# A change to a kernel

A Trainium2 kernel in raw Bass. Each change is traced through the code before it is run; then its result is given, and at the end why.

## The inputs

From the reference program:

~~~python
kernel_name = 'mk_pixart_seq_d1_seqx_r2_338e10'
~~~

The reference program's inputs, by name, type and shape:

~~~text
x: float32 [1, 4096, 512]
ctx_1024: float32 [1, 3202, 512]
cond_1024: float32 [1, 512]
L0_xcond_Wq: float32 [512, 512]
L0_xcond_bq: float32 [512]
L0_xcond_Wkv: float32 [512, 1024]
L0_xcond_bkv: float32 [1024]
L0_xcond_Wp: float32 [512, 512]
L0_xcond_bp: float32 [512]
L0_xcond_Wss_q: float32 [512, 1024]
L0_xcond_bss_q: float32 [1024]
L0_xcond_Wss_kv: float32 [512, 1024]
L0_xcond_bss_kv: float32 [1024]
~~~

## The kernel

This version passes the check below. Parts that the changes do not touch are left out, as marked.

~~~python
from contextlib import ExitStack
import concourse.bass as bass
from concourse import mybir
P = 128
F32 = mybir.dt.float32
I32 = mybir.dt.int32
ALU = mybir.AluOpType
ACT = mybir.ActivationFunctionType
AX_X = mybir.AxisListType.X
AX_XY = mybir.AxisListType.XY
RMAX = bass.bass_isa.ReduceOp.max
ds = bass.ds
# ... lines 13 to 16 left out
def cross_attention(nc, x, ctx, cond, Wq, bq, Wkv, bkv, Wp, bp, Wss_q, bss_q, Wss_kv, bss_kv, out):
    _, LQ, H = x.shape
    LKV = ctx.shape[1]
    DH = H // NH
    FT = H // P
    HG = P // DH
    NG = NH // HG
    QB = 512
    HB = QB // 2
    NB = LQ // QB
    TPB = QB // P
# ... lines 28 to 31 left out
    KB = -(-LKV // QB)
# ... lines 33 to 40 left out
    x2, ctx2, out2 = x[0], ctx[0], out[0]
# ... lines 42 to 46 left out
    h_dram = nc.dram_tensor("x_normal", [LQ, H], F32).ap()
    r_dram = nc.dram_tensor("l_recip", [NH, LQ], F32).ap()
# ... lines 49 to 59 left out
    def rows_of(h):
        return slice(h * DH, (h + 1) * DH)
    def halves_of(half):
        return slice(half * HB, (half + 1) * HB)
    def attention():
        with ExitStack() as st:
            def sb(name, shape, dt=F32):
                return st.enter_context(nc.sbuf_tensor(name, shape, dt))
            def sem(name):
                return st.enter_context(nc.semaphore(name))
            W = FT * QB
            wq = sb("wq", [P, FT, H])
            wp = sb("wp", [P, NG, H])
            qs = sb("qs", [P, NG, QB])
            xt = sb("xt", [P, FT, QB])
            xin = sb("xin", [P, TPB, H])
            ks = sb("ks", [P, NT * P])
            vg = sb("vg", [P, NT, P])
            kt = sb("kt", [P, NG, DH])
# ... lines 79 to 84 stand in the diff
            bss_b = sb("bss_b", [P, 2, HB])
            ss_row = sb("ss_row", [P, 2, HB])
            o_mid = bss_b[:, :, :].rearrange("p a b -> p (a b)")
            ident = sb("ident", [P, P])
# ... lines 89 to 96 left out
            silu_w = sb("silu_w", [P, FT, DH])
            stats = sb("stats", [P, TPB, 6])
            aggr = sb("aggr", [P, TPB, 2])
            var_eps = sb("var_eps", [P, TPB])
            rstd = sb("rstd", [P, TPB])
# ... lines 102 to 117 left out
            o_all = sb("o_all", [P, NG, QB])
            arena = sb("arena", [P, 14 * W])
            def part(i):
                return arena[:, i * W:(i + 1) * W]
            pt = [part(i).rearrange("p (h q) -> p h q", h=HG) for i in range(PR)]
            acc = [part(5 + i).rearrange("p (h q) -> p h q", h=HG) for i in range(2)]
            odd = [part(i).rearrange("p (h q) -> p h q", h=HG) for i in (7, 12)]
# ... lines 125 to 131 stand in the diff
            wss_q = arena[:, 4 * W:6 * W].rearrange("p (t n) -> p t n", t=FT)
            ct = [part(6 + i).rearrange("p (t q) -> p t q", t=FT) for i in range(2)]
            xs = [part(2 + i).rearrange("p (j f) -> p j f", j=TPB) for i in range(4)]
# ... lines 135 to 140 stand in the diff
            cond_in = sem("cond_in")
            bss_in = [sem(f"bss_in{i}") for i in range(2)]
# ... lines 143 to 147 left out
            wq_in = sem("wq_in")
# ... lines 149 to 151 left out
            x_in = sem("x_in")
            stat_step = sem("stat_step")
            rstd_ready = sem("rstd_ready")
            h_ready = sem("h_ready")
            t_ready = sem("t_ready")
            xt_ready = sem("xt_ready")
            kq_done = sem("kq_done")
            kq_taken = sem("kq_taken")
            v_done = sem("v_done")
            v_taken = sem("v_taken")
# ... lines 162 to 175 left out
            job_done = sem("job_done")
            job_taken = sem("job_taken")
# ... lines 178 to 185 left out
            r_in = sem("r_in")
# ... lines 187 to 196 stand in the diff
            part_done = sem("part_done")
            range_step = sem("range_step")
            flag_sum = sem("flag_sum")
# ... lines 200 to 224 stand in the diff
                    for g in range(NG):
                        u = NG * b + g
                        if g == 0:
# ... lines 228 to 239 stand in the diff
                            if b > 0:
# ... lines 241 to 249 left out
            JOBS = schedule()
# ... lines 251 to 254 left out
            def side_bank(u):
                return 7 - u % 2
# ... lines 257 to 585 left out
            with nc.Block() as block:
                @block.sync
                def _(sp):
                    def load_ctx(c):
                        if c >= 2:
                            sp.wait_ge(t_ready, FT * (seq_of(c - 2) + 1))
                        full = 1 if c == KB - 1 else TPB
                        sp.dma_start(cin[c % 2][:, 0:full, :], ctx2[c * QB:c * QB + full * P, :]
# ... lines 594 to 609 stand in the diff
                        if use > 0:
                            sp.wait_ge(xs_out[i], 16 * use)
                        sp.dma_start(xs[i], x2[b * QB:(b + 1) * QB, :].rearrange("(j p) f -> p j f", p=P)
                                     ).then_inc(xs_in[i], 16)
                    def store_stage(b):
                        i, use = stage(b)
                        sp.wait_ge(xs_ready[i], use + 1)
                        sp.dma_start(h_dram[b * QB:(b + 1) * QB, :].rearrange("(j p) f -> p j f", p=P), xs[i]
                                     ).then_inc(xs_out[i], 16)
                    def store_k(c):
                        n = QB if c < KB - 1 else LT
                        sp.wait_ge(kq_taken, kq_before(seq_of(c)) + FT)
                        sp.dma_start(k_dram[:, c * QB:c * QB + n].rearrange("(t p) q -> p t q", p=P),
                                     k_st[c % 2][:, :, 0:n]).then_inc(k_out[c % 2], 16)
                    def store_v(c):
                        full = TPB if c < KB - 1 else 1
                        sp.wait_ge(v_taken, v_before(seq_of(c)) + (TPB if c < KB - 1 else 2))
                        sp.dma_start(v_dram[c * QB:c * QB + full * P, :].rearrange("(j p) f -> p j f", p=P),
                                     v_st[c % 2][:, 0:full, :]).then_inc(v_out[c % 2], 16)
                        if c == KB - 1:
# ... lines 630 to 641 left out
                    def stored(c):
                        for par in range(2):
                            n = (c + 2 - par) // 2
                            sp.wait_ge(k_out[par], 16 * n)
                            sp.wait_ge(v_out[par], 16 * (n + (HG if c == KB - 1 and par == c % 2 else 0)))
                    def store_q(b, m):
# ... lines 648 to 654 stand in the diff
                        sp.wait_ge(job_taken, JOB["l", u] + 1)
                        sp.dma_start(l_dram[g * HG:(g + 1) * HG, b * QB:(b + 1) * QB],
                                     l_sb[0:P:DH, :]).then_inc(l_out, 16)
# ... lines 658 to 690 left out
                    def load_r(b, heads):
# ... lines 692 to 695 left out
                        for h in range(HG):
                            src = r_dram[0:heads, b * QB:(b + 1) * QB].rearrange("(g j) q -> j g q", j=HG)[h:h + 1, :, :]
# ... lines 698 to 710 stand in the diff
# ... lines 711 to 715 left out
                    for half in range(2):
                        sp.dma_start(wkv[:, :, half * H:(half + 1) * H],
                                     Wkv[:, half * H:(half + 1) * H].rearrange("(t p) n -> p t n", p=P)
# ... lines 719 to 735 stand in the diff
                        store_q(0, m)
                    for c in range(2, KB):
                        if c + 2 < KB:
                            load_ctx(c + 2)
# ... lines 740 to 768 stand in the diff
                    for b in range(NB):
                        for g in range(NG):
                            u = NG * b + g
# ... lines 772 to 779 stand in the diff
# ... lines 780 to 797 left out
# ... lines 798 to 809 stand in the diff
# ... lines 810 to 851 left out
                def _(pe):
                    def modulation_rows(w, n):
# ... lines 854 to 864 stand in the diff
                        for i in range(2):
# ... lines 866 to 874 stand in the diff
                                pe.wait_ge(xt_ready, FT * (s - 1) + f + 1)
# ... lines 876 to 879 left out
                    def keys_or_queries(s, m):
# ... lines 881 to 885 left out
                        if m == 0:
# ... lines 887 to 893 stand in the diff
                            if m == 0:
                                pe.wait_ge(xt_ready, FT * s + k + 1)
                            mm = nc.tensor.matmul(bank[:, 4 + 2 * (n % 2), 0:width], w[:, k, m * P:(m + 1) * P],
                                                  src[:, k, 0:width], start=(k == 0), stop=(k == FT - 1))
# ... lines 898 to 904 stand in the diff
# ... lines 905 to 931 left out
                    for s in range(N_SEQ):
                        kind, c = SEQ[s]
                        for i in range(FT):
# ... lines 935 to 937 left out
                            if kind == "c" and (c < KB - 1 or i == 0):
# ... lines 939 to 944 stand in the diff
# ... lines 945 to 949 left out
                    def scores(u, t):
                        g = u % NG
                        n = items(u) + 2 * t
                        if u == 0 and t == 0:
                            pe.wait_ge(xt_ready, FT * N_SEQ)
                            pe.wait_ge(kq_taken, KQ_JOBS)
# ... lines 956 to 962 stand in the diff
# ... lines 963 to 982 left out
                    def free(job):
                        if JOB[job] > 0:
                            pe.wait_ge(job_taken, JOB[job])
                        else:
# ... lines 987 to 998 stand in the diff
                    def denominators(u, of, half):
# ... lines 1000 to 1002 left out
                        for h in range(HG):
                            mm = nc.tensor.matmul(bank[rows_of(h), side_bank(u), halves_of(half)], ones[:, :],
                                                  acc[of % 2][:, h, halves_of(half)], start=True, stop=True,
# ... lines 1006 to 1021 stand in the diff
# ... lines 1022 to 1042 left out
                    def first_side(u, b, t):
                        if b > 0:
# ... lines 1045 to 1050 left out
                            if 16 <= t < 20:
# ... lines 1052 to 1060 stand in the diff
                            if 1 <= t < 5:
# ... lines 1062 to 1119 left out
                def _(act):
                    act.wait_ge(cond_in, 16)
# ... lines 1122 to 1133 stand in the diff
                    def modulate(s):
                        kind, c = SEQ[s]
# ... lines 1136 to 1148 stand in the diff
                        width = LT if kind == "c" and c == KB - 1 else QB
                        act.wait_ge(kq_done, n + 1)
# ... lines 1151 to 1161 left out
                    for s in range(N_SEQ):
                        for i in range(FT):
# ... lines 1164 to 1169 stand in the diff
                            act.wait_ge(consts, 6)
# ... lines 1171 to 1179 left out
                    def weights(u, t):
                        b, g = divmod(u, NG)
                        act.wait_ge(s_ready, items(u) + 2 * t + 1)
                        if NT * u + t - PR >= 0:
# ... lines 1184 to 1186 left out
                            else:
# ... lines 1188 to 1194 stand in the diff
                            if pair == 1:
                                act.wait_ge(s_ready, n + 1)
                            nc.scalar.activation(pt[t % PR][:, 2 * pair:2 * pair + 2, :], bank[:, first:first + 2, :],
                                                 ACT.Exp, scale=SCALE, bias=shift[:, g:g + 1]).then_inc(e_done, 1)
                    def finished(job):
                        act.wait_ge(job_done, DONE[job] + 1)
# ... lines 1201 to 1207 stand in the diff
                        if of > 0:
                            act.wait_ge(l_out, 16 * of)
                        nc.scalar.activation(l_sb[:, :], bank[:, side_bank(u), :], ACT.Copy).then_inc(job_taken, 1)
                    def take_tail(u, b):
                        finished(("p", b))
                        if b > 0:
# ... lines 1214 to 1224 stand in the diff
                            act.wait_ge(y_out[j], 16 * b)
# ... lines 1226 to 1234 left out
                    for u in range(UNITS):
                        b, g = divmod(u, NG)
                        for t in range(NT):
# ... lines 1238 to 1240 left out
                            if g == 0:
                                if b > 0 and t == 5:
                                    take_queries(u, b, 3, 0)
                                if b > 0 and t == 7:
# ... lines 1245 to 1256 stand in the diff
                                    take_output(u, b - 1, 0, 1)
# ... lines 1258 to 1276 left out
                def _(dve):
# ... lines 1278 to 1292 left out
                    def deviation(tiles, n):
# ... lines 1294 to 1296 left out
                        for j in tiles:
                            i = nc.vector.bn_aggr(aggr[:, j, :], stats[:, j, :])
# ... lines 1299 to 1306 stand in the diff
                        src = xin if kind == "x" else cin[c % 2]
# ... lines 1308 to 1313 left out
                        statistics(src, tiles, n)
# ... lines 1315 to 1339 stand in the diff
                    def modulation(w, n):
                        dve.wait_ge(v_done, n + 1)
# ... lines 1342 to 1353 stand in the diff
                        if c == KB - 1:
# ... lines 1355 to 1375 left out
                    take_values(1)
# ... lines 1377 to 1397 stand in the diff
                        if b > 0:
# ... lines 1399 to 1419 left out
                    def divide(b, groups):
                        dve.wait_ge(r_in, 16 * HG * (b + 1))
                        dve.wait_ge(tail_added, TAIL * (NG * b + groups))
                        if b > 0:
                            dve.wait_ge(job_done, DONE[y_last(b - 1, TPB - 1)] + 1)
                        for k in range(groups):
# ... lines 1426 to 1451 stand in the diff
                        if b > 0 and g == 1 and t == 17:
                            add_residual(b - 1, 1)
                        if b == NB - 1 and g == NG - 1:
                            if t == 10:
# ... lines 1456 to 1462 stand in the diff
# ... lines 1463 to 1511 left out
# ... lines 1512 to 1518 stand in the diff
# ... lines 1519 to 1523 left out
def kernel(**inputs):
# ... lines 1525 to 1530 left out
    for name in _INS:
        a = _np.ascontiguousarray(inputs[name])
        arrays[f"in_{name}_dram"] = a
        args.append(nc.dram_tensor(f"in_{name}_dram", a.shape, _mybir.dt.from_np(a.dtype), kind="ExternalInput").ap())
    shape = tuple(inputs['x'].shape)
    args.append(nc.dram_tensor("out_dram", shape, _mybir.dt.float32, kind="ExternalOutput").ap())
# ... lines 1537 to 1539 left out
~~~

## The check

Each version is built for the chip and then run in the instruction-level simulator with its race detector on. The run must end, and the outputs must be finite and agree with the reference within bounds. A version can fail by a data race, a semaphore race, a deadlock, NaN or inf, wrong values, a read of memory that it has not written, or a refusal by the build. The simulator fills memory that was never written with NaN and refuses most reads of bytes that still belong to an earlier tile.

## Change 1, to the kernel above

~~~diff
--- before.py
+++ after.py
@@ -79,6 +79,7 @@
             vt = sb("vt", [P, NG, TAIL])
             mod = sb("mod", [P, 2, 2 * FT])
             bq_c = sb("bq_c", [P, FT])
+            bq_in = sb("bq_in", [P, FT])
             bk_c = sb("bk_c", [P, FT])
             bv_b = sb("bv_b", [P, H])
             bp_b = sb("bp_b", [P, H])
@@ -125,7 +126,7 @@
             acc2 = odd[0]
             on = part(8).rearrange("p (g q) -> p g q", g=NG)
             r_b = part(9).rearrange("p (g q) -> p g q", g=NG)
-            xy = part(10).rearrange("p (j f) -> p j f", j=TPB)
+            xy = [part(i).rearrange("p (j f) -> p j f", j=TPB) for i in (10, 13)]
             y_sb = part(11).rearrange("p (j f) -> p j f", j=TPB)
             wkv = arena[:, 0:2 * W].rearrange("p (t n) -> p t n", t=FT)
             wss_kv = arena[:, 2 * W:4 * W].rearrange("p (t n) -> p t n", t=FT)
@@ -135,6 +136,8 @@
             cin = [part(8 + i).rearrange("p (j f) -> p j f", j=TPB) for i in range(2)]
             k_st = [part(10 + i).rearrange("p (t q) -> p t q", t=FT) for i in range(2)]
             v_st = [part(12 + i).rearrange("p (j f) -> p j f", j=TPB) for i in range(2)]
+            x_quarters = xin[:, :, :].rearrange("p j f -> p (j f)").rearrange("p (k t f) -> p k t f", t=FT, f=DH)
+            x_turned = xt[:, :, :].rearrange("p t (k q) -> p k t q", q=DH)
             bank = st.enter_context(nc.psum_tensor("bank", [P, 8, 512], F32))
             consts = sem("consts")
             fills = sem("fills")
@@ -187,10 +190,10 @@
             on_ready = sem("on_ready")
             xy_in = sem("xy_in")
             xy_ready = sem("xy_ready")
-            xl_in = sem("xl_in")
             y_added = sem("y_added")
             y_out = [sem(f"y_out{j}") for j in range(TPB)]
-            x_ready = sem("x_ready")
+            turned = sem("turned")
+            wq_scaled = sem("wq_scaled")
             xs_in = [sem(f"xs_in{i}") for i in range(4)]
             xs_ready = [sem(f"xs_ready{i}") for i in range(4)]
             xs_out = [sem(f"xs_out{i}") for i in range(4)]
@@ -200,25 +203,37 @@
             SEQ = [("c", 0), ("c", 1), ("x", 0)] + [("c", c) for c in range(2, KB)]
             N_SEQ = len(SEQ)
             SAMPLE_AFTER = 2
-            NORMS = [("s", 0), ("s", 1), ("s", 2), ("s", 3), ("s", 4), ("x", 2), ("s", 5), ("x", 3), ("s", 6), ("x", 4), ("x", 5),
-                     ("s", 7), ("x", 6), ("x", 7), ("x", 1)]
+            NORMS = [("s", 0), ("s", 1), ("s", 2), ("s", 3), ("s", 4), ("x", 1), ("s", 5), ("x", 2), ("s", 6), ("x", 3), ("x", 4),
+                     ("s", 7), ("x", 5), ("x", 6), ("x", 7)]
             NORM = {item: n for n, item in enumerate(NORMS)}
+            def mod_cols(row, c):
+                half = row[:, c // 2 * H:(c // 2 + 1) * H].rearrange("p (r t f) -> p t r f", r=HG, t=FT)
+                return half[:, 2 * (c % 2):2 * (c % 2) + 2, :, :]
             def stage(b):
-                return (b - 2) % 4, (b - 2) // 4
+                return (b - 1) % 4, (b - 1) // 4
             def seq_of(c):
                 return c if c < 2 else c + 1
             def kq_before(s):
                 return FT * s
             def v_before(s):
                 kind, c = SEQ[s]
-                done = 2 + (2 if s >= 1 else 0)
+                done = 2 + (2 if s >= 1 else 0) + (1 if s >= 2 else 0)
                 for k, n in SEQ[:s]:
                     if k == "c":
                         done += TPB
                 return done
             KQ_JOBS = FT * N_SEQ
-            V_JOBS = 2 + 2 + TPB * (KB - 1) + 2
+            V_JOBS = 2 + 2 + 1 + TPB * (KB - 1) + 2
+            BIAS_JOB = v_before(1) + 2
+            def v_job(s, j):
+                return v_before(s) + j + (1 if s == 1 and j >= 2 else 0)
             OUT_CUTS = (0, 176, 344, QB)
+            def q_parts(m):
+                return 3 if m == NG - 1 else 2
+            def q_cols(m, i):
+                return slice(OUT_CUTS[i], OUT_CUTS[i + 1]) if m == NG - 1 else halves_of(i)
+            def q_last(b, m):
+                return "q", b, m, q_parts(m) - 1
             def schedule():
                 jobs = []
                 for b in range(NB):
@@ -228,12 +243,8 @@
                             if b > 0:
                                 jobs.append(("q", b, 3, 0))
                                 jobs.append(("l", u - 1))
-                                jobs.append(("q", b, 3, 1))
-                            if b + 1 < NB:
-                                jobs.append(("x", b + 1, 0))
+                                jobs.extend(("q", b, 3, i) for i in range(1, q_parts(3)))
                             jobs.append(("p", b))
-                            if b + 1 < NB:
-                                jobs.extend(("x", b + 1, f) for f in range(1, FT))
                             if b > 0:
                                 jobs.extend(("y", b - 1, 0, i) for i in range(2))
                         else:
@@ -594,16 +605,17 @@
                                      .rearrange("(j p) f -> p j f", p=P)).then_inc(c_in[c % 2], 16)
                         if c == KB - 1:
                             sp.dma_start(cin[c % 2][0:TAIL, 1, :], ctx2[NT * P:LKV, :]).then_inc(c_in[c % 2], 16)
-                    def load_x(b):
+                    def load_quarters(b):
+                        i, use = stage(b)
                         if b == 1:
-                            sp.wait_ge(t_ready, FT * (2 + 1))
-                        elif b >= 2:
-                            i, use = stage(b)
-                            sp.wait_ge(job_done, DONE["x", b - 1, FT - 1] + 1)
-                            sp.wait_ge(xs_out[i], 16 * (use + 1))
-                        src = x2 if b < 2 else h_dram
-                        sp.dma_start(xin[:, :, :], src[b * QB:(b + 1) * QB, :].rearrange("(j p) f -> p j f", p=P)
-                                     ).then_inc(x_in, 16)
+                            sp.wait_ge(h_ready, 3)
+                        else:
+                            sp.wait_ge(turned, b - 1)
+                        sp.wait_ge(xs_out[i], 16 * (use + 1))
+                        for r in range(HG):
+                            src = h_dram[b * QB:(b + 1) * QB, r * P:(r + 1) * P]
+                            sp.dma_start(xin[rows_of(r), :, :].rearrange("p j f -> p (j f)").rearrange("p (k f) -> p k f", f=P),
+                                         src.rearrange("(k p) f -> p k f", p=DH)).then_inc(x_in, 16)
                     def load_stage(b):
                         i, use = stage(b)
                         sp.wait_ge(v_done, 1 if i < 2 else v_before(1) - 1)
@@ -648,7 +660,7 @@
                         if b == 0:
                             sp.wait_ge(kq_taken, kq_before(2) + m + 1)
                         else:
-                            sp.wait_ge(job_taken, JOB["q", b, m, 1] + 1)
+                            sp.wait_ge(job_taken, JOB[q_last(b, m)] + 1)
                         sp.dma_start(q_dram[m * P:(m + 1) * P, b * QB:(b + 1) * QB], qs[:, m, :]).then_inc(q_out[m], 16)
                     def store_l(u):
                         b, g = divmod(u, NG)
@@ -698,13 +710,10 @@
                             sp.dma_start(r_b[rows_of(h), 0:groups, :],
                                          src.broadcast_to([DH, groups, QB])).then_inc(r_in, 16)
                     def load_xy(b):
-                        if b == NB - 1:
-                            sp.wait_ge(job_done, DONE["x", b, FT - 1] + 1)
-                        elif b > 0:
-                            sp.wait_ge(y_added, TPB * b)
-                        dst = xin if b == NB - 1 else xy
-                        sp.dma_start(dst[:, :, :], x2[b * QB:(b + 1) * QB, :].rearrange("(j p) f -> p j f", p=P)
-                                     ).then_inc(xl_in if b == NB - 1 else xy_in, 16)
+                        if b > 1:
+                            sp.wait_ge(y_added, TPB * (b - 1))
+                        sp.dma_start(xy[b % 2][:, :, :], x2[b * QB:(b + 1) * QB, :].rearrange("(j p) f -> p j f", p=P)
+                                     ).then_inc(xy_in, 16)
                     def store_y(b, j):
                         sp.wait_ge(y_added, TPB * b + j + 1)
                         sp.dma_start(out2[b * QB + j * P:b * QB + (j + 1) * P, :], y_sb[:, j, :]).then_inc(y_out[j], 16)
@@ -719,17 +728,18 @@
                                      ).then_inc(wkv_in[half], 16)
                     load_ctx(1)
                     sp.dma_start(wss_q, Wss_q.rearrange("(t p) n -> p t n", p=P)).then_inc(wss_in[0], 16)
-                    load_x(0)
-                    sp.dma_start(wq[:, :, :], Wq.rearrange("(t p) n -> p t n", p=P)).then_inc(wq_in, 16)
+                    sp.dma_start(xin[:, :, :], x2[0:QB, :].rearrange("(j p) f -> p j f", p=P)).then_inc(x_in, 16)
+                    for r in range(HG):
+                        sp.dma_start(wq[rows_of(r), :, :], Wq[r * P:(r + 1) * P, :].rearrange("(t p) n -> p t n", p=DH)
+                                     ).then_inc(wq_in, 16)
                     load_ctx(2)
                     sp.dma_start(wp[:, :, :], Wp.rearrange("(g p) n -> p g n", p=P)).then_inc(wp_in, 16)
                     sp.dma_start(bp_b[:, :], bp.rearrange("(a n) -> a n", a=1).broadcast_to([P, H])).then_inc(bp_in, 16)
                     load_ctx(3)
                     store_k(0)
                     store_v(0)
-                    load_x(1)
+                    load_stage(1)
                     load_stage(2)
-                    load_stage(3)
                     store_k(1)
                     store_v(1)
                     for m in range(NG):
@@ -740,29 +750,32 @@
                         store_k(c)
                         store_v(c)
                         if c == 2:
-                            store_stage(2)
+                            store_stage(1)
+                            load_stage(3)
                             load_stage(4)
-                            load_stage(5)
                             stored(1)
                             load_kv(0, 0)
                         if c == 3:
-                            store_stage(3)
-                            load_stage(6)
+                            store_stage(2)
+                            load_stage(5)
                             stored(2)
                             load_kv(0, 1)
+                            load_stage(6)
+                        if c == 4:
+                            store_stage(3)
+                            store_stage(4)
                             load_stage(7)
-                        if c == 4:
-                            store_stage(4)
-                            store_stage(5)
                             stored(3)
                             load_kv(0, 2)
                         if c == 5:
+                            store_stage(5)
                             store_stage(6)
-                            store_stage(7)
                             stored(4)
                             load_kv(0, 3)
+                    store_stage(7)
                     stored(KB - 1)
                     load_kv(0, 4)
+                    load_quarters(1)
                     for k in range(TAIL):
                         sp.dma_start(vt[:, :, k], v_dram[NT * P + k, :].rearrange("(g p) -> p g", p=P),
                                      allow_slow_non_contiguous=True).then_inc(vt_in, 16)
@@ -772,8 +785,6 @@
                             more = u + 1 < UNITS
                             if u > 0:
                                 load_kv(u, NC - 1)
-                            if g == 0 and b > 0:
-                                load_xy(b - 1)
                             if more:
                                 load_kv(u + 1, 0)
                             if g == 1 and b > 0:
@@ -798,12 +809,12 @@
                             if more:
                                 load_kv(u + 1, 2)
                             load_tail(u)
-                            if g == 0 and b + 2 < NB:
-                                load_x(b + 2)
+                            if g == 1:
+                                load_xy(b)
+                            if g == 1 and b + 2 < NB:
+                                load_quarters(b + 2)
                             if g > 0 and b > 0:
                                 store_y(b - 1, g)
-                            if g == 0 and b == NB - 1:
-                                load_xy(b)
                             if more:
                                 load_kv(u + 1, 3)
                             if g > 0 and b + 1 < NB:
@@ -854,11 +865,14 @@
                         pe.wait_ge(wss_in[w], 16)
                         if n > 1:
                             pe.wait_ge(v_taken, n - 1)
-                        src = wss_kv if w == 1 else wss_q
                         for k in range(FT):
                             for c in range(HG):
-                                mm = nc.tensor.matmul(bank[rows_of(c), 5 + 2 * (n % 2), 0:HB], silu_w[:, k, :],
-                                                      src[:, k, c * HB:(c + 1) * HB], start=(k == 0), stop=(k == FT - 1))
+                                out = bank[rows_of(c), 5 + 2 * (n % 2), 0:HB]
+                                src = wss_kv[:, k, c * HB:(c + 1) * HB]
+                                if w == 0:
+                                    out = out.rearrange("p (t r f) -> p t r f", t=2, r=HG)
+                                    src = mod_cols(wss_q[:, k, :], c)
+                                mm = nc.tensor.matmul(out, silu_w[:, k, :], src, start=(k == 0), stop=(k == FT - 1))
                         mm.then_inc(v_done, 1)
                     def modulation_columns(w, n):
                         pe.wait_ge(v_taken, n)
@@ -866,9 +880,17 @@
                             mm = nc.tensor.matmul(bank[:, 5 + 2 * (n % 2), i:2 * FT:2], ss_row[:, w, i * P:(i + 1) * P],
                                                   ident[:, 0:P:DH], start=True, stop=True)
                         mm.then_inc(v_done, 1)
+                    def query_bias():
+                        pe.wait_ge(wq_in, 16 * HG)
+                        pe.wait_ge(v_taken, BIAS_JOB - 1)
+                        for m in range(NG):
+                            for k in range(FT):
+                                mm = nc.tensor.matmul(bank[:, 5 + 2 * (BIAS_JOB % 2), m:m + 1], wq[:, k, m * P:(m + 1) * P],
+                                                      mod[:, 0, FT + k:FT + k + 1], start=(k == 0), stop=(k == FT - 1))
+                        mm.then_inc(v_done, 1)
                     def transposes(s):
                         kind, c = SEQ[s]
-                        src = xin if kind == "x" else cin[c % 2]
+                        src = o_all if kind == "x" else cin[c % 2]
                         pe.wait_ge(h_ready, s + 1)
                         for f in range(FT):
                             if s > 0:
@@ -887,7 +909,7 @@
                             if s == 0:
                                 pe.wait_ge(wkv_in[0], 16)
                             if kind == "x":
-                                pe.wait_ge(wq_in, 16)
+                                pe.wait_ge(wq_scaled, 1)
                         if n >= 2:
                             pe.wait_ge(kq_taken, n - 1)
                         for k in range(FT):
@@ -898,7 +920,7 @@
                         mm.then_inc(kq_done, 1)
                     def values(s, j):
                         c = SEQ[s][1]
-                        n = v_before(s) + j
+                        n = v_job(s, j)
                         if s == 0 and j == 0:
                             pe.wait_ge(wkv_in[1], 16)
                         pe.wait_ge(v_taken, n - 1)
@@ -939,6 +961,8 @@
                                 values(s, i)
                             if kind == "c" and c == KB - 1 and i == 1:
                                 value_tail(s)
+                            if s == 1 and i == 1:
+                                query_bias()
                             if i == 1 and s + 1 < N_SEQ:
                                 if s == SAMPLE_AFTER + 1:
                                     pe.wait_ge(sample_max, NG)
@@ -956,7 +980,7 @@
                         if u == 0 and t == 1:
                             pe.wait_ge(v_taken, V_JOBS)
                         if t == 0 and u >= NG:
-                            pe.wait_ge(job_taken, JOB["q", u // NG, g, 1] + 1)
+                            pe.wait_ge(job_taken, JOB[q_last(u // NG, g)] + 1)
                         if t % CT == 0:
                             pe.wait_ge(k_in[t // CT], 32 * (u + 1))
                         for pair in range(2):
@@ -987,12 +1011,15 @@
                             pe.wait_ge(v_taken, V_JOBS)
                     def project_queries(u, b, m, half, k):
                         job = ("q", b, m, half)
+                        cols = q_cols(m, half)
                         if k == 0:
                             free(job)
+                        if k == 0 and m == 0 and half == 0:
+                            pe.wait_ge(turned, b)
                         for c in range(HG):
                             col = m * P + c * DH
-                            mm = nc.tensor.matmul(bank[rows_of(c), side_bank(u), halves_of(half)], wq[:, k, col:col + DH],
-                                                  xt[:, k, halves_of(half)], start=(k == 0), stop=(k == FT - 1),
+                            mm = nc.tensor.matmul(bank[rows_of(c), side_bank(u), cols], wq[:, k, col:col + DH],
+                                                  xt[:, k, cols], start=(k == 0), stop=(k == FT - 1),
                                                   skip_group_check=True)
                         if k == FT - 1:
                             mm.then_inc(job_done, 1)
@@ -1006,16 +1033,6 @@
                                                   skip_group_check=True)
                         if half == 1:
                             mm.then_inc(job_done, 1)
-                    def turn_queries(u, b, f):
-                        free(("x", b, f))
-                        if f == 0 and b == 1:
-                            pe.wait_ge(x_ready, 1)
-                        if f == 0 and b > 1:
-                            pe.wait_ge(x_in, 16 * (b + 1))
-                        for j in range(TPB):
-                            mm = nc.tensor.transpose(bank[:, side_bank(u), j * P:(j + 1) * P],
-                                                     xin[:, j, f * P:(f + 1) * P], ident[:, :])
-                        mm.then_inc(job_done, 1)
                     def tail_scores(u, b):
                         free(("p", b))
                         if b == 0:
@@ -1052,9 +1069,9 @@
                                 output(u, b - 1, 0, 0, t - 16)
                             if 20 <= t < 24:
                                 output(u, b - 1, 0, 1, t - 20)
-                        if b + 1 < NB and t in (11, 13, 14, 15):
-                            turn_queries(u, b + 1, max(t - 12, 0))
-                        if t == 12:
+                        if b > 0 and 11 <= t < 15:
+                            project_queries(u, b, 3, 2, t - 11)
+                        if t == 15:
                             tail_scores(u, b)
                     def later_side(u, b, g, t):
                         if b > 0:
@@ -1122,12 +1139,18 @@
                     nc.scalar.activation(silu_e[:, :], cond_c[:, :], ACT.Exp, scale=-1.0).then_inc(silu_step, 1)
                     for w, bias in ((1, bss_kv), (0, bss_q)):
                         for c in range(HG):
-                            act.dma_start(bss_b[rows_of(c), w, :],
-                                          bias[c * HB:(c + 1) * HB].rearrange("(a n) -> a n", a=1)
-                                          .broadcast_to([DH, HB])).then_inc(bss_in[w], 16)
+                            row = bias.rearrange("(a n) -> a n", a=1)
+                            if w == 1:
+                                act.dma_start(bss_b[rows_of(c), w, :], row[:, c * HB:(c + 1) * HB].broadcast_to([DH, HB])
+                                              ).then_inc(bss_in[w], 16)
+                            else:
+                                for t in range(2):
+                                    act.dma_start(bss_b[rows_of(c), w, t * P:(t + 1) * P].rearrange("p (r f) -> p r f", r=HG),
+                                                  mod_cols(row, c)[:, t, :, :].broadcast_to([DH, HG, DH])
+                                                  ).then_inc(bss_in[w], 16)
                     act.dma_start(bk_c[:, :], bkv[0:H].rearrange("(t p) -> p t", p=P),
                                   allow_slow_non_contiguous=True).then_inc(bias_in, 16)
-                    act.dma_start(bq_c[:, :], bq.rearrange("(t p) -> p t", p=P),
+                    act.dma_start(bq_in[:, :], bq.rearrange("(t p) -> p t", p=P),
                                   allow_slow_non_contiguous=True).then_inc(bias_in, 16)
                     act.dma_start(bv_b[:, :], bkv[H:2 * H].rearrange("(a n) -> a n", a=1)
                                   .broadcast_to([P, H])).then_inc(bias_in, 16)
@@ -1136,13 +1159,21 @@
                         w = 1 if kind == "c" else 0
                         dst = xt if kind == "x" else ct[c % 2]
                         width = QB if c < KB - 1 else 2 * P
-                        if s == 0 or kind == "x":
-                            act.wait_ge(v_taken, 2 if w == 1 else v_before(1))
+                        if s == 0:
+                            act.wait_ge(v_taken, 2)
                         for f in range(FT):
                             act.wait_ge(t_ready, FT * s + f + 1)
+                            if kind == "x":
+                                nc.scalar.activation(dst[:, f, :], bank[:, f, :], ACT.Copy).then_inc(xt_ready, 1)
+                                continue
                             nc.scalar.activation(dst[:, f, 0:width], bank[:, f, 0:width], ACT.Identity,
                                                  scale=mod[:, w, f:f + 1],
                                                  bias=mod[:, w, FT + f:FT + f + 1]).then_inc(xt_ready, 1)
+                    def scale_queries():
+                        act.wait_ge(v_done, BIAS_JOB + 1)
+                        for k in range(FT):
+                            i = nc.scalar.activation(wq[:, k, :], wq[:, k, :], ACT.Copy, scale=mod[:, 0, k:k + 1])
+                        i.then_inc(wq_scaled, 1)
                     def take_keys_or_queries(s, m):
                         kind, c = SEQ[s]
                         n = kq_before(s) + m
@@ -1164,6 +1195,8 @@
                             take_keys_or_queries(s, i)
                             if i == 1 and s + 1 < N_SEQ:
                                 modulate(s + 1)
+                            if s == 1 and i == 2:
+                                scale_queries()
                         if s == 5:
                             act.wait_ge(group_max, 1)
                             nc.scalar.activation(shift[:, :], g_max[:, :], ACT.Copy, scale=-SCALE).then_inc(shift_ready, 1)
@@ -1188,7 +1221,7 @@
                                 act.wait_ge(p_added, added(u) + add_of(t - PR))
                         if u == 0 and t == 2:
                             for i in range(3):
-                                act.wait_ge(xs_out[i], 32 if i < 2 else 16)
+                                act.wait_ge(xs_out[i], 32)
                         for pair in range(2):
                             n = items(u) + 2 * t + pair
                             first = 2 * (n % RING)
@@ -1201,7 +1234,7 @@
                     def take_queries(u, b, m, half):
                         finished(("q", b, m, half))
                         act.wait_ge(q_out[m], 16 * b)
-                        nc.scalar.activation(qs[:, m, halves_of(half)], bank[:, side_bank(u), halves_of(half)],
+                        nc.scalar.activation(qs[:, m, q_cols(m, half)], bank[:, side_bank(u), q_cols(m, half)],
                                              ACT.Identity, bias=bq_c[:, m:m + 1]).then_inc(job_taken, 1)
                     def take_denominators(u, of):
                         finished(("l", of))
@@ -1214,11 +1247,6 @@
                             act.wait_ge(pt_out, 16 * NG * b)
                         nc.scalar.activation(p_tail[:, :], bank[:, side_bank(u), :], ACT.Exp, scale=SCALE,
                                              bias=shift_t[:, :]).then_inc(job_taken, 1)
-                    def modulate_queries(u, b, f):
-                        finished(("x", b, f))
-                        nc.scalar.activation(xt[:, f, :], bank[:, side_bank(u), :], ACT.Identity,
-                                             scale=mod[:, 0, f:f + 1], bias=mod[:, 0, FT + f:FT + f + 1]
-                                             ).then_inc(job_taken, 1)
                     def take_output(u, b, j, i):
                         finished(("y", b, j, i))
                         if b > 0:
@@ -1245,12 +1273,10 @@
                                     take_denominators(u, u - 1)
                                 if b > 0 and t == 11:
                                     take_queries(u, b, 3, 1)
-                                if b + 1 < NB and t == 12:
-                                    modulate_queries(u, b + 1, 0)
-                                if t == 13:
+                                if b > 0 and t == 15:
+                                    take_queries(u, b, 3, 2)
+                                if t == 16:
                                     take_tail(u, b)
-                                if b + 1 < NB and 14 <= t < 17:
-                                    modulate_queries(u, b + 1, t - 13)
                                 if b > 0 and t == 20:
                                     take_output(u, b - 1, 0, 0)
                                 if b > 0 and t == 24:
@@ -1299,8 +1325,12 @@
                         i.then_inc(stat_step, 1)
                         dve.wait_ge(stat_step, 3 * n + 2)
                         nc.vector.tensor_scalar_add(var_eps[:, :], aggr[:, :, 1], EPS).then_inc(stat_step, 1)
-                    def normalise(src, j):
-                        return nc.vector.tensor_scalar(src[:, j, :], src[:, j, :], aggr[:, j, 0:1], rstd[:, j:j + 1],
+                    def normalise(src, j, dst):
+                        to, rows = dst[:, j, :], src[:, j, :]
+                        if dst is o_all:
+                            to = to.rearrange("p (t r f) -> p r t f", t=FT, r=HG)
+                            rows = rows.rearrange("p (r t f) -> p r t f", t=FT, r=HG)
+                        return nc.vector.tensor_scalar(to, rows, aggr[:, j, 0:1], rstd[:, j:j + 1],
                                                        ALU.subtract, ALU.mult)
                     def prepare(s):
                         kind, c = SEQ[s]
@@ -1315,25 +1345,21 @@
                         deviation(tiles, n)
                         dve.wait_ge(rstd_ready, n + 1)
                         for j in tiles:
-                            i = normalise(src, j)
+                            i = normalise(src, j, o_all if kind == "x" else src)
                         i.then_inc(h_ready, 1)
                     def prepare_rows(b):
                         n = NORM["x", b]
-                        if b == 1:
-                            dve.wait_ge(x_in, 32)
-                            src, ready = xin, x_ready
-                        else:
-                            i, use = stage(b)
-                            dve.wait_ge(xs_in[i], 16 * (use + 1))
-                            src, ready = xs[i], xs_ready[i]
+                        i, use = stage(b)
+                        dve.wait_ge(xs_in[i], 16 * (use + 1))
+                        src, ready = xs[i], xs_ready[i]
                         statistics(src, range(TPB), n)
                         deviation(range(TPB), n)
                         dve.wait_ge(rstd_ready, n + 1)
                         for j in range(TPB):
-                            i = normalise(src, j)
+                            i = normalise(src, j, src)
                         i.then_inc(ready, 1)
                     def modulation_row(w, n):
-                        dve.wait_ge(bss_in[w], 16 * HG)
+                        dve.wait_ge(bss_in[w], 16 * HG * (2 - w))
                         dve.wait_ge(v_done, n + 1)
                         nc.vector.tensor_tensor(ss_row[:, w, :], bank[:, 5 + 2 * (n % 2), 0:HB], bss_b[:, w, :], ALU.add
                                                 ).then_inc(v_taken, 1)
@@ -1342,12 +1368,18 @@
                         src = bank[:, 5 + 2 * (n % 2), 0:2 * FT]
                         nc.vector.tensor_scalar_add(mod[:, w, 0:FT], src[:, 0:FT], 1.0)
                         nc.vector.tensor_copy(mod[:, w, FT:2 * FT], src[:, FT:2 * FT]).then_inc(v_taken, 1)
+                    def query_bias():
+                        dve.wait_ge(v_done, BIAS_JOB + 1)
+                        nc.vector.tensor_tensor(bq_c[:, :], bank[:, 5 + 2 * (BIAS_JOB % 2), 0:NG], bq_in[:, :], ALU.add
+                                                ).then_inc(v_taken, 1)
                     def take_values(s):
                         c = SEQ[s][1]
                         if c >= 2:
                             dve.wait_ge(v_out[c % 2], 16 * (c // 2))
                         for j in range(TPB if c < KB - 1 else 1):
-                            n = v_before(s) + j
+                            n = v_job(s, j)
+                            if n == BIAS_JOB + 1:
+                                query_bias()
                             dve.wait_ge(v_done, n + 1)
                             nc.vector.tensor_tensor(v_st[c % 2][:, j, :], bank[:, 5 + 2 * (n % 2), :], bv_b[:, :],
                                                     ALU.add).then_inc(v_taken, 1)
@@ -1377,21 +1409,21 @@
                     prepare(3)
                     prepare(4)
                     sample_maxima()
-                    prepare_rows(2)
+                    prepare_rows(1)
                     for s in range(3, N_SEQ):
                         take_values(s)
                         if s + 2 < N_SEQ:
                             prepare(s + 2)
                         if s == 3:
+                            prepare_rows(2)
+                        if s == 4:
                             prepare_rows(3)
-                        if s == 4:
                             prepare_rows(4)
+                        if s == 5:
                             prepare_rows(5)
-                        if s == 5:
                             prepare_rows(6)
+                        if s == 6:
                             prepare_rows(7)
-                        if s == 6:
-                            prepare_rows(1)
                     def invert(b, heads):
                         rows = slice(0, heads * P // NH)
                         dve.wait_ge(l_in, 16 * (1 + TAIL) * (b + 1))
@@ -1426,26 +1458,30 @@
                             nc.vector.tensor_tensor(on[:, k, :], o_all[:, k, :], r_b[:, k, :], ALU.mult
                                                     ).then_inc(on_ready, 1)
                     def add_bias(b):
-                        if b == NB - 1:
-                            dve.wait_ge(xl_in, 16)
-                        else:
-                            dve.wait_ge(xy_in, 16 * (b + 1))
+                        dve.wait_ge(xy_in, 16 * (b + 1))
                         dve.wait_ge(bp_in, 16)
-                        rows = xin if b == NB - 1 else xy
+                        rows = xy[b % 2]
                         nc.vector.tensor_tensor(rows[:, :, :], rows[:, :, :], bp_b[:, :].unsqueeze(1).broadcast_to([P, TPB, H]),
                                                 ALU.add).then_inc(xy_ready, 1)
                     def add_residual(b, j):
                         dve.wait_ge(job_taken, JOB[y_last(b, j)] + 1)
                         dve.wait_ge(xy_ready, b + 1)
-                        nc.vector.tensor_tensor(y_sb[:, j, :], y_sb[:, j, :], xy[:, j, :], ALU.add).then_inc(y_added, 1)
+                        nc.vector.tensor_tensor(y_sb[:, j, :], y_sb[:, j, :], xy[b % 2][:, j, :], ALU.add).then_inc(y_added, 1)
+                    def turn_queries(b):
+                        dve.wait_ge(x_in, 16 + 16 * HG * b)
+                        if b == 1:
+                            dve.wait_ge(kq_done, kq_before(3))
+                        else:
+                            dve.wait_ge(job_done, DONE[q_last(b - 1, NG - 1)] + 1)
+                        nc.vector.transpose(x_turned, x_quarters).then_inc(turned, 1)
                     def first_side(b, t):
+                        if b + 1 < NB and t == 18:
+                            turn_queries(b + 1)
                         if b > 0:
                             if t == 10:
                                 invert(b - 1, NH)
                             if t == 14:
                                 divide(b - 1, NG)
-                            if t == 20:
-                                add_bias(b - 1)
                     def later_side(b, g, t):
                         if b > 0 and t == (3 if g == 1 else 17):
                             add_residual(b - 1, 0 if g == 1 else g)
@@ -1456,7 +1492,7 @@
                                 invert(b, NH - HG)
                             if t == 15:
                                 divide(b, NG - 1)
-                        if b == NB - 1 and g == 2 and t == 10:
+                        if g == 2 and t == 10:
                             add_bias(b)
                     for u in range(UNITS):
                         b, g = divmod(u, NG)
@@ -1512,7 +1548,7 @@
                     nc.vector.tensor_tensor(l_ok[:, 2:3], l_ok[:, 0:1], l_ok[:, 1:2], ALU.mult).then_inc(range_step, 1)
                     for j in range(TPB):
                         dve.wait_ge(part_done, j + 1)
-                        nc.vector.tensor_tensor(y_sb[:, j, :], bank[:, j, :], xin[:, j, :], ALU.add).then_inc(y_added, 1)
+                        nc.vector.tensor_tensor(y_sb[:, j, :], bank[:, j, :], xy[(NB - 1) % 2][:, j, :], ALU.add).then_inc(y_added, 1)
                     dve.wait_ge(flag_sum, 1)
                     nc.vector.tensor_scalar(flag[:, :], bank[0:1, 7, 0:1], P - 0.5, None, ALU.is_lt).then_inc(flag_ready, 1)
                     with again(dve):
~~~

### Trace

1. Hunks in order.
- New SBUF tensor `bq_in` [P, FT].
- `xy` becomes two slots, arena parts 10 and 13.
- Views `x_quarters` of `xin` and `x_turned` of `xt`.
- Semaphores `xl_in`, `x_ready` go; `turned`, `wq_scaled` come.
- `NORMS`, `stage`, `v_before`, `V_JOBS`, `BIAS_JOB`, `v_job`, `q_parts`, `q_cols`, `q_last`, `mod_cols`; the "x" jobs leave `schedule`.
- SP: `load_quarters` replaces `load_x`; `load_xy`, `wq` loads, stage loads and stores reordered.
- PE: permuted `modulation_rows`, new `query_bias`, `transposes` from `o_all`, `values` by `v_job`, three-part last query, `turn_queries` removed.
- ACT: permuted `bss_q` loads, plain copy into `xt`, `scale_queries`, `take_queries` by `q_cols`.
- DVE: `normalise` with destination, `query_bias`, `turn_queries` by 32×32 transpose, `add_bias` moved.

2. Feature permutation. With H=512, DH=32, HG=FT=NG=4, `wq[rows_of(r), t]` holds Wq row 128r+32t+p at partition 32r+p. For the first block, `normalise` writes `o_all` in (t r f) order from (r t f), so the PE transpose of chunk t puts feature 128r+32t+f on partition 32r+f. These agree. For later blocks, `load_quarters` puts token 32k+p, features 128r.. on partition 32r+p. `x_quarters` and `x_turned` are both [128, 16, 4, 32]. The Trainium skill's VectorE page says the transpose works on independent 32×32 blocks, so `xt[32r+f, t, 32k+q]` receives token 32k+q, feature 128r+32t+f. This also agrees.

3. Modulation. `mod_cols(row, c)` gives t in {2(c%2), 2(c%2)+1}, ordered (t r f), so columns i·128+32r+f hold the feature of t=2(c%2)+i. `modulation_columns` sends row 32c, slice i, to column 2c+i. Columns 0..3 are scale and 4..7 shift, permuted like `wq`. The bias takes 4·2=8 DMAs, or 128 increments, and the wait is `16 * HG * (2 - w)`=128 for w=0 and 64 for w=1. Closed.

4. Folding the modulation. `query_bias` forms Wq^T·shift from unscaled `wq`. ACT then scales `wq` only after `act.wait_ge(v_done, BIAS_JOB + 1)`, and PE reads scaled `wq` after `wq_scaled` ≥ 1. `bq_in` is loaded by ACT under `bias_in`, and the new name is read by the DVE add. The wait on `bias_in` is not among the printed lines; the counter and load count are unchanged. Open on that wait only.

5. Numbering of v jobs. `v_before(0)`=2 and `v_before(1)`=2+2+4=8. `BIAS_JOB`=10. For s=1 `v_job` gives j=0→8, j=1→9, j=2→11, j=3→12. `v_before(2)`=2+2+1+8=13. So sequence 1 now holds five jobs, 8 to 12. PE issues the bias after i=1, between jobs 9 and 11. DVE runs `query_bias()` when n==11, also between them. Banks: job 10 is on bank 5, last used by job 8, and `v_taken` ≥ 9 covers that. Job 11 is on bank 7 and waits `v_taken` ≥ 10, covering job 9. The producing and taking sides agree.

6. Who else counts `v_taken`? `store_v` is outside every SP hunk (the hunks end at old line 609 and resume at 648), so it still reads `sp.wait_ge(v_taken, v_before(seq_of(c)) + (TPB if c < KB - 1 else 2))`. For c=0 that is 2+4=6, so jobs 0..5 are taken: right. For c=1 it is 8+4=12, so jobs 0..11 are taken. Job 12 is `values(1, 3)`, whose DVE write goes to `v_st[1][:, 3, :]`. Before the change that write was job 11 and 12 was enough. Now 13 is needed. For c=2, `v_before(3)`=13, jobs 13..16, threshold 17: right. Only c=1 is one short.

7. Does anything else order the store after job 12? SP's sequence before `store_v(1)` is `load_ctx(3)` (`t_ready` ≥ 8), `store_k(0)`, `store_v(0)`, `load_stage(1)` and `load_stage(2)` (`v_done` ≥ 1, since their slots are 0 and 1), then `store_k(1)` with `kq_taken` ≥ kq_before(1)+4=8. That last count is raised by ACT after `keys_or_queries(1, 3)`. ACT's added wait in `scale_queries` is `v_done` ≥ 11, which is job 10. Even had PE issued the values of i=3 before its keys, `kq_taken` is an ACT counter and says nothing of the DVE addition. DVE's own `v_taken` increment for job 12 signals that write, and it carries the count from 12 to 13, past the threshold.

8. Overlap of bytes. The DMA source is `v_st[c % 2][:, 0:full, :]` with full=TPB=4 for c=1, so it reads all four j slices of part 13, j=3 included. DVE's `tensor_tensor(v_st[c % 2][:, j, :], ...)` with j=3 writes the same bytes. The read and the write are unordered. Could the read instead meet memory never written? Possibly, because j=3 of part 13 has no earlier printed writer. However, by then PE has finished the keys of i=3, so job 12 is close behind, and the missing order exists on every schedule whichever comes first.

9. Is `xy[1]` on part 13 a second conflict? `load_xy(1)` is issued in unit 5, after SP passed `stored(KB - 1)`, so `v_st[1]` has been read out. Reuse of a slot waits `y_added` ≥ 4(b-1), which covers `add_residual(b-2, 3)`. Closed.

10. `load_quarters(b)`. For b=1 it waits `h_ready` ≥ 3, after the last read of `xin` by the first normalise; later it waits `turned` ≥ b-1. The HBM rows are covered by `xs_out`. `turn_queries(b+1)` writes `xt` after `DONE[q_last(b, 3)]`, or after `kq_done` ≥ 12 for the first, and reads `xin` after 16+64·(b+1) increments, which is the total of every load so far. PE waits `turned` ≥ b. Closed.

11. Three-part query job. The cuts 0,176,344,512 cover the 512 columns, and the schedule order q0, l, q1, q2, p, y matches PE steps up to t=11..14, 15, 16. ACT takes q2 at t=15 and the tail at t=16. No cycle appears in the printed lines.

12. Weighing. The fault of steps 6 to 8 holds on every schedule and arises early, in the prologue: the store of `v_st[1]` is released by the take of job 11 while job 12 still has to write slice 3. On a chip, stale values in `v_dram` rows 896 to 1023 could be its consequence. The forecast is a data race in SBUF between the SP DMA read and the DVE write, reported before any value check.

Verdict before the run: it fails with a data race (chance of passing: 4 in 100).

### Result

The version failed with a data race.

~~~text
RaceCondition: Single-core race (core 0)
WRITE(arena) without proper synchronization with prior op READ(arena) that updates v_out1 to 16, but this WRITE only waited on v_out1 >= 0. The prior op is SDMA packets on HWDGE queue of SP (qSPDynamicHW) engines 0,1,2,3,4,5,6,7,8,9,10,11,12,13,14,15 (#24 on engine 0).
Prior Instruction I-84 :  SP DMACopy wait:S[v_taken]>=12 out=[dt.float32@v_full_set+262144:[[512, 128], [65536, 4], [1, 512]]] in=[dt.float32@arena_set+26624:[[28672, 128], [512, 4], [1, 512]]] queue=qSPDynamicHW mode=Copy oob_is_err=True cce_op=AluOpType.bypass single_packet=False ant_dge_precooked=True  update:S[v_out1]+=16
Current Instruction I-25602 : DVE TensorTensor wait:S[v_done]>=13 out=[dt.float32@arena_set+28160:[[28672, 128], [1, 512]]] in=[dt.float32@bank_set+2560:[[4096, 128], [1, 512]], dt.float32@bv_b_set:[[512, 128], [1, 512]]] op=AluOpType.add  update:S[v_taken]++1
~~~

## Trying a fix

Step 6 found it: I-84 is `store_v(1)`, waiting `v_taken` >= 12; I-25602 is job 12, writing arena 28160, slice 3 of part 13 (26624 + 1536). The wait must count 13. Deriving it from `v_job` follows the inserted bias job for that chunk alone.

~~~diff
--- before.py
+++ after.py
@@ -636,5 +636,5 @@
                     def store_v(c):
                         full = TPB if c < KB - 1 else 1
-                        sp.wait_ge(v_taken, v_before(seq_of(c)) + (TPB if c < KB - 1 else 2))
+                        sp.wait_ge(v_taken, v_job(seq_of(c), TPB - 1 if c < KB - 1 else 1) + 1)
                         sp.dma_start(v_dram[c * QB:c * QB + full * P, :].rearrange("(j p) f -> p j f", p=P),
                                      v_st[c % 2][:, 0:full, :]).then_inc(v_out[c % 2], 16)
~~~

`v_job(1, 3) + 1` is 13, so the store follows all four slice writes. Chunk 0 keeps 6, chunk 2 keeps 17, and the last chunk keeps `v_before` + 2. No deadlock is expected: job 12 needs only loads issued before this store. The race stopped the run in the prologue, so a later fault in the quarter loads, the turned queries or the three-part jobs could still show. Chance of passing: 77 in 100.

The patched version passed the check.

The pass confirms that a count of 13 orders the store of chunk 1 after its last slice write, and that no later fault stops the run in the simulator; the patched version was not run on a chip. The patch cures the fault. It leaves the thresholds of the other chunks as they were, keeps the whole change, and gives up only the overlap with job 12 that was the race.

## Why change 1 failed

The deciding rule comes from the code and the message: a wait on a shared count must reach the increment of the last producer whose bytes the waiting instruction reads, unless another wait or an explicit drain already orders that producer before it. Before the change slice 3 was job 11, so 8 + 4 = 12 was right.

A chip could be harmed too. The DMA is released one DVE addition early and can send rows 896 to 1023 of `v_dram` before they are computed; on a chip, not run.

The trace in hindsight. Step 6 decided it, and steps 7 and 8 hold: they found no other order and the overlapping slice.

Step 4 left open the wait on `bias_in` before `bq_in` is read, because it is not printed. The patched version changes only `store_v`, so its pass settles that doubt in the simulator and shows no fault there in `xy`, `load_quarters` or the three-part query. The stale values of step 12 were not seen: the race stopped the run.

To carry over. When a job is inserted into a sequence counted by one semaphore, recompute every wait threshold on that semaphore, including those in functions the diff leaves alone, against the number of the last producer each one must cover.
